# A change to a kernel

A Trainium2 kernel in raw Bass. Each change is traced through the code before it is run; then its result is given, and at the end why.

## The inputs

From the reference program:

~~~python
kernel_name = 'mk_hybrid_d1_jaxref_r8_50ffb7'
~~~

The reference program's inputs, by name, type and shape:

~~~text
L0_attn_a_x: float32 [16, 256, 128]
L0_attn_a_Wq: float32 [128, 128]
L0_attn_a_Wk: float32 [128, 128]
L0_attn_a_Wv: float32 [128, 128]
L0_attn_a_Wo: float32 [128, 128]
L0_attn_a_bo: float32 [128]
L0_attn_a_rel_emb: float32 [32, 16]
L0_attn_b_Wq: float32 [128, 1024]
L0_attn_b_Wkv: float32 [128, 2048]
L0_attn_b_Wout: float32 [1024, 128]
L0_attn_b_bout: float32 [128]
L0_ffn_gate_w: float32 [16, 128]
L0_ffn_Wg: float32 [16, 256, 128]
L0_ffn_Wu: float32 [16, 256, 128]
L0_ffn_Wd: float32 [16, 128, 256]
L0_ffn_Ws_g: float32 [256, 128]
L0_ffn_Ws_u: float32 [256, 128]
L0_ffn_Ws_d: float32 [128, 256]
~~~

## The kernel

This version passes the check below. Parts that the changes do not touch are left out, as marked.

~~~python
import math
from contextlib import ExitStack, contextmanager
import numpy as np
import concourse.bass as bass
from concourse import mybir
F32 = mybir.dt.float32
F32R = mybir.dt.float32r
BF16 = mybir.dt.bfloat16
ALU = mybir.AluOpType
ACT = mybir.ActivationFunctionType
AX = mybir.AxisListType
NB = 16
N = 256
D = 128
# ... lines 15 to 24 left out
def need(eng, sem, value):
    if isinstance(value, int) and value <= 0:
        return
    eng.wait_ge(sem, value)
def values(eng, *terms):
    return [t if isinstance(t, int) else eng.snap(t) for t in terms]
def stats_tiles(nc, dve, chain, x, b, stat, mv, gate):
    for half in range(NH):
# ... lines 33 to 35 left out
    for half in range(NH):
        last = nc.vector.bn_aggr(mv[:, half, :], stat[:, half, :])
# ... lines 38 to 43 left out
def norm_tiles(nc, x, b, mv, rstd, xn):
    for half in range(NH):
        last = nc.vector.tensor_scalar(xn[:, half, :], x[:, 2 * b + half, :], mv[:, half, 0:1],
                                       rstd[:, 1, half:half + 1], ALU.subtract, ALU.mult)
    return last
class Chain:
# ... lines 50 to 54 left out
    def reach(self, n=None):
        self.eng.wait_ge(self.sem, self.base + (self.n if n is None else n))
    def close(self):
        assert self.n == self.links, (self.n, self.links)
def causal_attention(nc, ctx, x, ident, x_in, wq, wk, wv, wo, bo, rel_emb, buckets):
# ... lines 60 to 62 left out
    LT, LP, LN_ = 2, 4, 6
# ... lines 64 to 66 left out
    def sb(name, shape, dt=F32):
        return ctx.enter_context(nc.sbuf_tensor("a_" + name, shape, dt))
    def bank(name):
        return ctx.enter_context(nc.psum_tensor("a_" + name, [128, 512], F32))
# ... lines 71 to 79 left out
    xn = sb("xn", [128, NH, D])
    xt_hi, xt_lo = sb("xt_hi", [128, N], F32R), sb("xt_lo", [128, N], F32R)
# ... lines 82 to 97 left out
    OT, ON, QK, M = bank("OT"), bank("ON"), bank("QK"), bank("M")
    names = ("w_loaded rel_loaded hot_loaded x0_loaded x_loaded bo_loaded w_split dist_done dist_copied dist_stored "
             "bias_loaded v_cleared prep mv veps rstd sc mx ex tr ptv pta ot ots on o of ofs wo x_done xn_r xt xth xtl qk q1 rs q2 q3 kept "
# ... lines 101 to 115 left out
    def real(b):
        return not (isinstance(b, int) and b < 0)
    blk = ctx.enter_context(nc.Block())
    @blk.sync
    def _(sp):
# ... lines 121 to 147 left out
        def iteration(b, par, attend, prep):
            if prep:
# ... lines 150 to 152 left out
    def _(pool):
# ... lines 154 to 165 left out
        def prep(b):
            pool.wait_ge(s["q2"], b + 1)
            if not (isinstance(b, int) and b == 0):
                pool.wait_ge(s["kept"], 96 * b)
            nc.gpsimd.tensor_tensor(part[2][:, :], rest[:, :], part[1][:, :], ALU.subtract).then_inc(s["q3"], 1)
# ... lines 171 to 176 left out
        prep(0)
        def iteration(b, par, attend, pr):
            if pr:
                prep_r(b + 1)
                prep(b + 1)
        stepper(pool, iteration)
    @blk.tensor
    def _(pe):
# ... lines 185 to 187 left out
        nc.tensor.matmul(M[0:H, 0:384], rel[0:33, :], hot[0:33, :], start=True, stop=True).then_inc(s["dist_done"], 1)
        def transpose_x(b):
            pe.wait_ge(s["xn_r"], b + 1)
            if isinstance(b, int) and b == 0:
                pe.wait_ge(s["dist_copied"], 1)
            need(pe, s["x_done"], b - 2)
            for half in range(NH):
                last = nc.tensor.transpose(M[:, 128 * half:128 * half + 128], xn[:, half, :], ident[:, :])
            last.then_inc(s["xt"], 1)
        def project(b):
            pe.wait_ge(s["w_split"], 2)
            pe.wait_ge(s["xtl"], b + 1)
            need(pe, s["rs"], b)
            for side in range(2):
                out = QK[:, N * side:N * side + N]
                nc.tensor.matmul(out, w_hi[:, side, :], xt_hi[:, :], start=True, stop=False)
                nc.tensor.matmul(out, w_hi[:, side, :], xt_lo[:, :], start=False, stop=False)
                last = nc.tensor.matmul(out, w_lo[:, side, :], xt_hi[:, :], start=False, stop=True)
            last.then_inc(s["qk"], 1)
            for half in range(NH):
                out, cols = M[:, D * half:D * half + D], slice(128 * half, 128 * half + 128)
                nc.tensor.matmul(out, xt_hi[:, cols], w_hi[:, 2, :], start=True, stop=False)
                nc.tensor.matmul(out, xt_lo[:, cols], w_hi[:, 2, :], start=False, stop=False)
                last = nc.tensor.matmul(out, xt_hi[:, cols], w_lo[:, 2, :], start=False, stop=True)
            last.then_inc(s["v"], 1)
        def scores(b, par, h):
            if h == 0:
                pe.wait_ge(s["packed"], 16 * NDMA * (b + 1))
            need(pe, s["mx"], H * b + h - 1)
            q, k = qk_pack[0][par][:, h, :], qk_pack[1][par][:, h, :]
            nc.tensor.matmul(S[h % 2][:, 0:128], q[:, 0:128], k[:, 0:128], start=True, stop=True)
            nc.tensor.matmul(S[h % 2][:, 128:384], q[:, 128:256], k[:, :], start=True, stop=True).then_inc(s["sc"], 1)
        def transpose_p(b, h):
# ... lines 221 to 230 left out
            for c in range(3):
                last = nc.tensor.transpose(PT[h % 2][:, TB[c]:TB[c] + 128], prob[h % 4][:, 128 * c:128 * c + 128],
                                           ident[:, :])
# ... lines 234 to 247 left out
        def turn_o(b, j):
            pe.wait_ge(s["ots"], GROUPS * b + j + 1)
            need(pe, s["o"], GROUPS * b + j)
            for half in range(NH):
                last = nc.tensor.transpose(ON[:, 128 * half:128 * half + 128], o_t[:, 128 * half:128 * half + 128],
                                           ident[:, :])
            last.then_inc(s["on"], 1)
        def turn_back(b, free_of):
            pe.wait_ge(s["o"], GROUPS * (b + 1))
            need(pe, s["vs"], free_of)
            for half in range(NH):
                last = nc.tensor.transpose(M[:, 128 * half:128 * half + 128], o[:, half, :], ident[:, :])
            last.then_inc(s["of"], 1)
        def project_out(b):
            pe.wait_ge(s["ofs"], b + 1)
            for half in range(NH):
                last = nc.tensor.matmul(M[:, D * half:D * half + D], of_t[:, 128 * half:128 * half + 128],
# ... lines 265 to 267 left out
        project(0)
        def iteration(b, par, attend, prep):
            for step in range(H if attend else 12):
                if attend:
                    scores(b, par, step)
                n, h = lagged(b, step, LT)
                if real(n) and (attend or step < LT):
                    transpose_p(n, h)
                n, h = lagged(b, step, LP)
                if h % 4 == 3 and real(n) and (attend or step < LP):
                    attend_v(n, par if step >= LP else 1 - par, h // 4)
# ... lines 279 to 281 left out
                if step == 3 and prep:
                    transpose_x(b + 1)
                if step == 5 and prep:
                    project(b + 1)
                if step == 9 and real(b - 1):
                    turn_back(b - 1, b + 2 if prep else 0)
# ... lines 288 to 291 left out
    def _(act):
        def prep_a(b):
            act.wait_ge(s["xt"], b + 1)
            need(act, s["v"], b)
            nc.scalar.copy(xt_hi[:, :], M[:, 0:N]).then_inc(s["xth"], 1)
        def prep_b(b):
            act.wait_ge(s["qk"], b + 1)
            need(act, s["kept"], 96 * b)
            nc.scalar.copy(part[0][:, :], QK[:, :]).then_inc(s["q1"], 1)
        def prep_c(b, par):
            act.wait_ge(s["v"], b + 1)
            if isinstance(b, int) and b == 0:
                act.wait_ge(s["v_cleared"], 2)
            need(act, s["ot"], GROUPS * (b - 1))
            nc.scalar.copy(v_pad[par][:, :, :, 0:DH],
                           M[:, 0:NH * D].rearrange("p (t h r) -> p t h r", t=NH, r=DH)).then_inc(s["vs"], 1)
        def prep_d(b):
            act.wait_ge(s["rs"], b + 1)
            nc.scalar.copy(part[1][:, :], rest[:, :]).then_inc(s["q2"], 1)
        def exps(b, h):
            act.wait_ge(s["mx"], H * b + h + 1)
            nc.scalar.activation(prob[h % 4][:, 0:128], prob[h % 4][:, 0:128], ACT.Exp, bias=shift[:, h % 4, 0:1], scale=-1.0)
            nc.scalar.activation(prob[h % 4][:, 128:384], prob[h % 4][:, 128:384], ACT.Exp, bias=shift[:, h % 4, 1:2],
                                 scale=-1.0).then_inc(s["ex"], 1)
        def copy_p(b, h):
# ... lines 317 to 321 left out
            nc.scalar.copy(prob_t[h % 8][:, :], PT[h % 2][:, 0:384]).then_inc(s["pta"], 1)
        def copy_o(b, j):
            act.wait_ge(s["ot"], GROUPS * b + j + 1)
            need(act, s["on"], GROUPS * b + j)
            nc.scalar.copy(o_t[:, :], OT[:, 0:N]).then_inc(s["ots"], 1)
# ... lines 327 to 330 left out
        def iteration(b, par, attend, prep):
            for step in range(H if attend else 12):
                if attend:
                    exps(b, step)
                n, h = lagged(b, step, LT)
                if ev_act(h) and real(n) and (attend or step < LT):
                    copy_p(n, h)
                n, h = lagged(b, step, LP)
                if h % 4 == 3 and real(n) and (attend or step < LP):
                    copy_o(n, h // 4)
                if prep:
# ... lines 342 to 349 left out
                if step == 9 and real(b - 1):
                    act.wait_ge(s["of"], b)
                    nc.scalar.copy(of_t[:, :], M[:, 0:N]).then_inc(s["ofs"], 1)
        stepper(act, iteration)
    @blk.vector
    def _(dve):
# ... lines 356 to 358 left out
        nc.vector.tensor_tensor(w_lo[:, :, :], w_in[:, 0:3, :], w_hi[:, :, :].bitcast(F32), ALU.subtract).then_inc(s["w_split"], 1)
        dve.wait_ge(s["dist_done"], 1)
        nc.vector.tensor_scalar(dist_bias[:, :], M[0:H, 0:384], 1.0 / SCALE, None, ALU.mult).then_inc(s["dist_copied"], 1)
        dve.wait_ge(s["x0_loaded"], 16)
        def prep_a(b):
            chain = Chain(dve, s["prep"], 3, b)
# ... lines 365 to 367 left out
        def prep_n(b):
            dve.wait_ge(s["rstd"], b + 1)
            need(dve, s["xt"], b)
            norm_tiles(nc, x, b, mv, rstd, xn).then_inc(s["xn_r"], 1)
        def prep_b(b):
            dve.wait_ge(s["xth"], b + 1)
            nc.vector.tensor_tensor(xt_lo[:, :], M[:, 0:N], xt_hi[:, :].bitcast(F32), ALU.subtract).then_inc(s["xtl"], 1)
        def prep_c(b):
            dve.wait_ge(s["q1"], b + 1)
            need(dve, s["q3"], b)
            nc.vector.tensor_tensor(rest[:, :], QK[:, :], part[0][:, :], ALU.subtract).then_inc(s["rs"], 1)
        def copy_and_bias(b, h, cb, ch, attend, copy):
# ... lines 380 to 382 left out
            if copy:
# ... lines 384 to 415 left out
        def iteration(b, par, attend, prep):
            for step in range(H if attend else 12):
                n, h = lagged(b, step, LT)
                copy_and_bias(b, step, n, h, attend, not ev_act(h) and real(n) and (attend or step < LT))
# ... lines 420 to 422 left out
                if prep:
# ... lines 424 to 431 left out
                if step == 11 and real(b - 1):
# ... lines 433 to 435 left out
                    nc.vector.tensor_tensor(x[:, tiles, :], x[:, tiles, :], M[:, 0:N].rearrange("p (t d) -> p t d", t=NH),
# ... lines 437 to 446 left out
def within(b, count):
    return not isinstance(b, int) or 0 <= b < count
def expert_choice_ffn(nc, tag, x, ident, gate_w, wg, wu, wd, ws_g, ws_u, ws_d, slots):
# ... lines 450 to 456 left out
    with ExitStack() as ctx:
        def sb(name, shape, dt=F32):
            return ctx.enter_context(nc.sbuf_tensor(tag + name, shape, dt))
# ... lines 460 to 464 left out
        with ExitStack() as sub:
            normalise_and_share(nc, tag + "s_", sub, x, ident, gate_w, ws_g, ws_u, ws_d, slots, logits, xn_all, slot,
                                E, F, FT, CAP)
        with ExitStack() as sub:
            route(nc, tag + "r_", sub, ident, logits, weight, place, E, CAP, BG, NG)
        with ExitStack() as mid:
# ... lines 471 to 478 left out
            with ExitStack() as sub:
                combine(nc, tag + "c_", sub, x, ident, place, weight, slot, eo_all, E, CAP, NJ)
def normalise_and_share(nc, tag, ctx, x, ident, gate_w, ws_g, ws_u, ws_d, slots, logits, xn_all, slot, E, F, FT, CAP):
    sb = lambda name, shape, dt=F32: ctx.enter_context(nc.sbuf_tensor(tag + name, shape, dt))
    bank = lambda name: ctx.enter_context(nc.psum_tensor(tag + name, [128, 512], F32))
# ... lines 484 to 488 left out
    xn = [sb(f"xn{u}", [128, NH, D]) for u in range(2)]
    xt_hi = [sb(f"xt_hi{u}", [128, N], F32R) for u in range(2)]
    xt_lo = [sb(f"xt_lo{u}", [128, N], F32R) for u in range(2)]
# ... lines 492 to 495 left out
    names = "w_loaded d_loaded split ready mv veps rstd prep xn kept xt xth xtl gu lg lgc gel hid y xadd"
# ... lines 497 to 506 left out
    def _(pool):
# ... lines 508 to 510 left out
        def iteration(it, par):
            if within(it, NB):
                pool.wait_ge(s["mv"], it + 1)
                need(pool, s["xn"], it - 1)
                rstd_tiles(nc, pool, mv[:, par], consts, rstd[:, par], s["veps"], it + 1).then_inc(s["rstd"], 1)
            b = it - 1
            if within(b, NB):
                pool.wait_ge(s["xn"], b + 1)
                nc.gpsimd.tensor_copy(xn_all[:, bass.ds(2 * b, NH), :], xn[1 - par][:, :, :]).then_inc(s["kept"], 1)
# ... lines 520 to 522 left out
    def _(dve):
        dve.wait_ge(s["w_loaded"], 48)
        dve.wait_ge(s["split"], 1)
        nc.vector.tensor_tensor(w_lo[:, :], w_in[:, :], w_hi[:, :].bitcast(F32), ALU.subtract).then_inc(s["split"], 1)
        def iteration(it, par):
            b = it - 2
            if within(b, NB):
                dve.wait_ge(s["xth"], b + 1)
                need(dve, s["lg"], b - 1)
                nc.vector.tensor_tensor(xt_lo[par][:, :], XT[par][:, 0:N], xt_hi[par][:, :].bitcast(F32),
                                        ALU.subtract).then_inc(s["xtl"], 1)
# ... lines 534 to 545 left out
            if within(b, NB):
# ... lines 547 to 549 left out
                norm_tiles(nc, x, b, mv[:, 1 - par], rstd[:, 1 - par], xn[1 - par]).then_inc(s["xn"], 1)
            if within(it, NB):
                chain = Chain(dve, s["prep"], 3, it)
# ... lines 553 to 556 left out
    def _(act):
        act.wait_ge(s["w_loaded"], 48)
        nc.scalar.copy(w_hi[:, :], w_in[:, :]).then_inc(s["split"], 1)
        def iteration(it, par):
            b = it - 1
            if within(b, NB):
                act.wait_ge(s["xt"], b + 1)
                need(act, s["lg"], b - 1)
                nc.scalar.copy(xt_hi[1 - par][:, :], XT[1 - par][:, 0:N]).then_inc(s["xth"], 1)
            b = it - 2
            if within(b, NB):
# ... lines 568 to 572 left out
                nc.scalar.copy(logits[:, :, bass.ds(b, 1), :].rearrange("p t a e -> p t (a e)"),
# ... lines 574 to 576 left out
    def _(pe):
        pe.wait_ge(s["d_loaded"], 32)
        pe.wait_ge(s["split"], 2)
        def iteration(it, par):
            b = it - 1
            if within(b, NB):
                pe.wait_ge(s["xn"], b + 1)
                need(pe, s["xtl"], b - 1)
                for half in range(NH):
                    last = nc.tensor.transpose(XT[1 - par][:, 128 * half:128 * half + 128], xn[1 - par][:, half, :],
                                               ident[:, :])
                last.then_inc(s["xt"], 1)
            b = it - 2
            if within(b, NB):
                pe.wait_ge(s["xtl"], b + 1)
                need(pe, s["hid"], b - 1)
                for bank_, at in ((G[par], 0), (U[par], F)):
                    for t in range(FT):
                        out, cols = bank_[:, N * t:N * t + N], slice(at + 128 * t, at + 128 * t + 128)
                        nc.tensor.matmul(out, w_hi[:, cols], xt_hi[par][:, :], start=True, stop=False)
                        nc.tensor.matmul(out, w_hi[:, cols], xt_lo[par][:, :], start=False, stop=False)
                        last = nc.tensor.matmul(out, w_lo[:, cols], xt_hi[par][:, :], start=False, stop=True)
                last.then_inc(s["gu"], 1)
                need(pe, s["lgc"], b)
                for half in range(NH):
                    out, rows, cols = L[:, E * half:E * half + E], slice(128 * half, 128 * half + 128), slice(2 * F, C)
                    nc.tensor.matmul(out, xt_hi[par][:, rows], w_hi[:, cols], start=True, stop=False)
                    nc.tensor.matmul(out, xt_lo[par][:, rows], w_hi[:, cols], start=False, stop=False)
                    last = nc.tensor.matmul(out, xt_hi[par][:, rows], w_lo[:, cols], start=False, stop=True)
# ... lines 606 to 616 left out
def route(nc, tag, ctx, ident, logits, weight, place, E, CAP, BG, NG):
# ... lines 618 to 634 left out
    def _(pe):
        pe.wait_ge(s["weighed"], 1)
        for g in range(NG):
            for half in range(NH):
                tiles = weight[:, half, BG * g:BG * (g + 1), :].rearrange("p b e -> p (b e)")
                last = nc.tensor.transpose(W[g][:, 128 * half:128 * half + 128], tiles, ident[:, :])
            last.then_inc(s["turned"], 1)
        for g in range(NG):
            pe.wait_ge(s["back"], g + 1)
            for half in range(NH):
                last = nc.tensor.transpose(P[g][:, 128 * half:128 * half + 128], ranked[:, g, 128 * half:128 * half + 128],
                                           ident[:, :])
            last.then_inc(s["turned"], 1)
    @blk.vector
    def _(dve):
# ... lines 650 to 655 left out
        nc.vector.tensor_tensor(low[:, :, :], flat(logits), over(top[:, :]), ALU.subtract).then_inc(s["low"], 1)
# ... lines 657 to 687 left out
def gather(nc, tag, ctx, xn_all, place, slot, xg_hi, xg_lo, E, CAP):
    sb = lambda name, shape, dt=F32: ctx.enter_context(nc.sbuf_tensor(tag + name, shape, dt))
    bank = lambda name: ctx.enter_context(nc.psum_tensor(tag + name, [128, 512], F32))
# ... lines 691 to 698 left out
    def _(pool):
        def iteration(it, par):
            if within(it, NB):
                pool.wait_ge(s["hi"], it + 1)
                need(pool, s["got"], it - 1)
                nc.gpsimd.tensor_tensor(xs_lo[par][:, :, :], xn_all[:, bass.ds(2 * it, NH), :],
                                        xs_hi[par][:, :, :].bitcast(F32), ALU.subtract).then_inc(s["lo"], 1)
        pipelined(pool, iteration, NB, DEPTH, LEAD)
    @blk.scalar
    def _(act):
        def iteration(it, par):
            if within(it, NB):
                need(act, s["got"], it - 1)
                nc.scalar.copy(xs_hi[par][:, :, :], xn_all[:, bass.ds(2 * it, NH), :]).then_inc(s["hi"], 1)
            b = it - 1
            if within(b, NB):
                act.wait_ge(s["got"], b + 1)
                nc.scalar.copy(xg_hi[:, :, bass.ds(b, 1), :].rearrange("p e a c -> p e (a c)"),
# ... lines 717 to 746 left out
def experts(nc, tag, ctx, xg_hi, xg_lo, wg, wu, wd, eo_all, E, F, FT, CAP):
# ... lines 748 to 751 left out
    bank = lambda name: ctx.enter_context(nc.psum_tensor(tag + name, [128, 512], F32))
# ... lines 753 to 772 left out
    def _(sp):
# ... lines 774 to 785 left out
        def iteration(e, u, i):
            if not (isinstance(e, int) and e + 2 >= E):
                load(e + 2, (u + 2) % UNROLL, i + (u + 2) // UNROLL)
            if not (isinstance(e, int) and e == 0):
# ... lines 790 to 806 left out
    def _(act):
        def iteration(e, u, i):
            if within(e, E):
                act.wait_ge(s[f"w_in{u % 2}"], 32 * half_count(e, u, i))
                need(act, s["gu"], FT * (e - 1))
                nc.scalar.copy(w_hi[u % 2][:, :, :], w_in[u % 2][:, :, :]).then_inc(s["w_hi"], 1)
# ... lines 813 to 820 left out
    def _(pool):
        def iteration(e, u, i):
            if within(e, E):
                pool.wait_ge(s["w_hi"], e + 1)
                nc.gpsimd.tensor_tensor(w_lo[u % 2][:, :, :], w_in[u % 2][:, :, :], w_hi[u % 2][:, :, :].bitcast(F32),
                                        ALU.subtract).then_inc(s["w_lo"], 1)
        turns(pool, iteration)
    @blk.vector
    def _(dve):
# ... lines 830 to 834 left out
        def iteration(e, u, i):
            if not (isinstance(e, int) and e == 0):
# ... lines 837 to 841 left out
            if not (isinstance(e, int) and e < 2):
# ... lines 843 to 847 left out
    def _(pe):
# ... lines 849 to 857 left out
        def iteration(e, u, i):
# ... lines 859 to 870 left out
            if not (isinstance(e, int) and e == 0):
                down(e - 1, (u - 1) % UNROLL, i - 1 if u == 0 else i)
        turns(pe, iteration)
def combine(nc, tag, ctx, x, ident, place, weight, slot, eo_all, E, CAP, NJ):
    sb = lambda name, shape, dt=F32: ctx.enter_context(nc.sbuf_tensor(tag + name, shape, dt))
    bank = lambda name: ctx.enter_context(nc.psum_tensor(tag + name, [128, 512], F32))
# ... lines 877 to 913 left out
    def _(act):
        def iteration(it, par):
            b = it - 1
            if within(b, NB):
                act.wait_ge(s["t0"], b + 1)
                need(act, s["y"], b - 1)
                nc.scalar.copy(mix_t[1 - par][:, 0:2, :], T[1 - par][0][:, :].rearrange("p (j s) -> p j s", j=2)).then_inc(s["ta"], 1)
        pipelined(act, iteration, NB, DEPTH, LEAD)
    @blk.tensor
    def _(pe):
        def iteration(it, par):
            if within(it, NB):
                pe.wait_ge(s["mix"], it + 1)
                for k, (freed, signal) in enumerate((("ta", "t0"), ("tv", "t1"))):
                    need(pe, s[freed], it - 1)
                    for j in range(2 * k, 2 * k + 2):
                        for half in range(NH):
                            at = N * (j % 2) + 128 * half
                            last = nc.tensor.transpose(
                                T[par][k][:, at:at + 128],
                                mix[par][:, half, 4 * j:4 * j + 4, :].rearrange("p e c -> p (e c)"), ident[:, :])
                    last.then_inc(s[signal], 1)
            b = it - 1
            if within(b, NB):
                pe.wait_ge(s["ta"], b + 1)
                pe.wait_ge(s["tv"], b + 1)
                need(pe, s["xadd"], b - 1)
                for half in range(NH):
                    for j in range(NJ):
                        rows = eo_all[:, bass.ds(b, 1), j, :].rearrange("p a d -> p (a d)")
                        last = nc.tensor.matmul(Y[1 - par][:, D * half:D * half + D],
                                                mix_t[1 - par][:, j, 128 * half:128 * half + 128], rows,
                                                start=(j == 0), stop=(j == NJ - 1))
                last.then_inc(s["y"], 1)
        pipelined(pe, iteration, NB, DEPTH, LEAD)
def rotary_attention(nc, ctx, x, ident, wqk, wv, wout, bout, cos, sin):
# ... lines 950 to 956 stand in the diff
        return ctx.enter_context(nc.psum_tensor("b_" + name, [128, 512], F32))
    CW = 3 * H * DH
    VC = 2 * H * DH
    w_in, w_hi, w_lo = sb("w_in", [128, CW]), sb("w_hi", [128, CW], F32R), sb("w_lo", [128, CW], F32R)
    w_out = sb("w_out", [128, PAIRS, D])
    b_all = sb("b_all", [128, D])
    turn_c, turn_s = sb("turn_c", [128, W]), sb("turn_s", [128, W])
    stat, mv, rstd = sb("stat", [128, NH, 6]), sb("mv", [128, NH, 2]), sb("rstd", [128, 2, NH])
    gate, consts, ones = sb("gate", [128, 1]), sb("consts", [128, 2]), sb("ones", [128, 1, 1, 1])
    xn = sb("xn", [128, NH, D])
    xt_hi, xt_lo = sb("xt_hi", [128, N], F32R), sb("xt_lo", [128, N], F32R)
    swapped = [sb(f"swapped{u}", [128, W]) for u in range(2)]
    scaled = [sb(f"scaled{u}", [128, W]) for u in range(2)]
    turned = sb("turned", [128, W])
    qk = sb("qk", [128, PAIRS, W])
    v = [sb(f"v{u}", [128, NH, H * DH]) for u in range(2)]
    prob = [sb(f"prob{n}", [128, 2, N]) for n in range(4)]
    prob_t = [sb(f"prob_t{n}", [128, 2, N]) for n in range(4)]
    shift, total, r_sum = sb("shift", [128, 4, 2]), sb("total", [128, 4, 2]), sb("r_sum", [128, 4, 2])
    r_wide = [sb(f"r_wide{u}", [128, NH, 2, DH]) for u in range(2)]
    r_t = sb("r_t", [128, N])
    o_t = sb("o_t", [128, PAIRS, N])
    S, PT = [bank("S0"), bank("S1")], [bank("PT0"), bank("PT1")]
    OT, M, QK, VY = bank("OT"), bank("M"), bank("QK"), bank("VY")
    names = ("w_loaded c_loaded hi split ready prep mv veps rstd xn xb xt xth xtl qkp sw tu qk vp vs "
             "sc mx ex tr pt rc rw nt nts ot o y xadd")
    s = ctx.enter_context(semaphores(nc, "b_", names))
    LOOPS = (NB - 2) // 2
    DRAIN = 10
    def stepper(eng, iteration):
# ... lines 987 to 994 left out
    def due(b, step, lag, attend):
        n, h = lagged(b, step, lag)
        return (n, h) if (not isinstance(n, int) or n >= 0) and (attend or step < lag) else None
    def projecting(b, step, prep):
        if step in (1, 3):
            return (b, PAIRS - 2 + step // 2) if within(b, NB) else None
        if step % 2 and prep:
            return b + 1, step // 2 - 2
        return None
# ... lines 1004 to 1016 left out
    def _(pool):
        nc.gpsimd.memset(consts[:, 0:1], EPS)
        nc.gpsimd.memset(consts[:, 1:2], -0.5)
        nc.gpsimd.memset(ones[:, :, :, :], 1.0).then_inc(s["ready"], 1)
        pool.wait_ge(s["ready"], 1)
        pool.wait_ge(s["c_loaded"], 64)
        def prep_r(b):
            pool.wait_ge(s["mv"], b + 1)
            rstd_tiles(nc, pool, mv, consts, rstd, s["veps"], b + 1).then_inc(s["rstd"], 1)
        def prep_x(b):
            pool.wait_ge(s["xn"], b + 1)
            nc.gpsimd.tensor_tensor(x[:, bass.ds(2 * b, 2), :], x[:, bass.ds(2 * b, 2), :],
                                    b_all[:, :].rearrange("p (a d) -> p a d", a=1).broadcast_to([128, NH, D]),
                                    ALU.add).then_inc(s["xb"], 1)
        def rotate(b, p):
            pool.wait_ge(s["sw"], PAIRS * b + p + 1)
            need(pool, s["qk"], PAIRS * b + p)
            nc.gpsimd.tensor_tensor(turned[:, :], swapped[p % 2][:, :], turn_s[:, :], ALU.mult).then_inc(s["tu"], 1)
            pool.wait_ge(s["tu"], PAIRS * b + p + 1)
            need(pool, s["sc"], H * (b - 1) + 2 * p + 2)
            nc.gpsimd.tensor_tensor(qk[:, p, :], scaled[p % 2][:, :], turned[:, :], ALU.add).then_inc(s["qk"], 1)
        def widen(b, h):
            pool.wait_ge(s["rc"], H * b + h + 1)
            need(pool, s["nt"], PAIRS * b + h // 2 - 1)
            two = r_sum[:, h % 4 - 1:h % 4 + 1, :].rearrange("p h (t a) -> p t h a", a=1)
            nc.gpsimd.tensor_tensor(r_wide[(h // 2) % 2][:, :, :, :], two.broadcast_to([128, NH, 2, DH]),
                                    ones[:, :, :, :].broadcast_to([128, NH, 2, DH]), ALU.mult).then_inc(s["rw"], 1)
        prep_r(0)
        prep_x(0)
        for p in range(PAIRS - 2):
            rotate(0, p)
        def iteration(b, par, attend, prep):
            for step in range(H if attend else DRAIN):
                if (pq := projecting(b, step, prep)) is not None:
                    rotate(*pq)
                if (nh := due(b, step, LT, attend)) is not None and nh[1] % 2:
                    widen(*nh)
                if prep and step == 0:
                    prep_r(b + 1)
                if prep and step == 2:
                    prep_x(b + 1)
        stepper(pool, iteration)
    @blk.tensor
    def _(pe):
        pe.wait_ge(s["c_loaded"], 64)
        pe.wait_ge(s["split"], 1)
        def transpose_x(b):
            pe.wait_ge(s["xn"], b + 1)
            need(pe, s["nts"], PAIRS * (b - 1))
            for half in range(NH):
                last = nc.tensor.transpose(M[:, 128 * half:128 * half + 128], xn[:, half, :], ident[:, :])
            last.then_inc(s["xt"], 1)
        def project(b, p):
            pe.wait_ge(s["xtl"], b + 1)
            need(pe, s["sw"], PAIRS * b + p)
            for k in range(2):
                out, cols = QK[:, N * k:N * k + N], slice(128 * (2 * p + k), 128 * (2 * p + k) + 128)
                nc.tensor.matmul(out, w_hi[:, cols], xt_hi[:, :], start=True, stop=False)
                nc.tensor.matmul(out, w_hi[:, cols], xt_lo[:, :], start=False, stop=False)
                last = nc.tensor.matmul(out, w_lo[:, cols], xt_hi[:, :], start=False, stop=True)
            last.then_inc(s["qkp"], 1)
        def project_v(b, c):
            pe.wait_ge(s["xtl"], b + 1)
            need(pe, s["vs"], 4 * b + c)
            if c == 0:
                need(pe, s["xadd"], b - 1)
            rows = slice(128 * (c // 2), 128 * (c // 2) + 128)
            cols = slice(VC + 512 * (c % 2), VC + 512 * (c % 2) + 512)
            nc.tensor.matmul(VY[:, :], xt_hi[:, rows], w_hi[:, cols], start=True, stop=False)
            nc.tensor.matmul(VY[:, :], xt_lo[:, rows], w_hi[:, cols], start=False, stop=False)
            nc.tensor.matmul(VY[:, :], xt_hi[:, rows], w_lo[:, cols], start=False, stop=True).then_inc(s["vp"], 1)
        def scores(b, h):
            pe.wait_ge(s["qk"], PAIRS * b + h // 2 + 1)
            need(pe, s["ex"], H * b + h - 1)
            rows = slice(DH * (h % 2), DH * (h % 2) + DH)
            q, k = qk[rows, h // 2, 0:N], qk[rows, h // 2, N:W]
            for t in range(NH):
                last = nc.tensor.matmul(S[h % 2][:, N * t:N * t + N], q[:, 128 * t:128 * t + 128], k[:, :],
                                        start=True, stop=True)
            last.then_inc(s["sc"], 1)
        def transpose_p(b, h):
            pe.wait_ge(s["ex"], H * b + h + 1)
            need(pe, s["pt"], H * b + h - 1)
            for t in range(NH):
                for kt in range(NH):
                    last = nc.tensor.transpose(PT[h % 2][:, N * kt + 128 * t:N * kt + 128 * t + 128],
                                               prob[h % 4][:, t, 128 * kt:128 * kt + 128], ident[:, :])
            last.then_inc(s["tr"], 1)
        def attend_v(b, par, p):
            pe.wait_ge(s["pt"], H * b + 2 * p + 2)
            if p == 0:
                pe.wait_ge(s["vs"], 4 * (b + 1))
            need(pe, s["o"], PAIRS * b + p)
            for kt in range(NH):
                for g in range(2):
                    h = 2 * p + g
                    last = nc.tensor.matmul(OT[DH * g:DH * g + DH, 0:N], v[par][:, kt, DH * h:DH * h + DH],
                                            prob_t[h % 4][:, kt, :], start=(kt == 0), stop=(kt == NH - 1))
            last.then_inc(s["ot"], 1)
        def turn_sums(b, p):
            pe.wait_ge(s["rw"], PAIRS * b + p + 1)
            need(pe, s["nts"], PAIRS * b + p)
            if p == 0:
                pe.wait_ge(s["xtl"], min(b + 2, NB) if isinstance(b, int) else b + 2)
            for t in range(NH):
                last = nc.tensor.transpose(M[:, 128 * t:128 * t + 128],
                                           r_wide[p % 2][:, t, :, :].rearrange("p h d -> p (h d)"), ident[:, :])
            last.then_inc(s["nt"], 1)
        def project_out(b):
            pe.wait_ge(s["o"], PAIRS * (b + 1))
            pe.wait_ge(s["vs"], 4 * min(b + 2, NB) if isinstance(b, int) else 4 * (b + 2))
            for half in range(NH):
                for p in range(PAIRS):
                    last = nc.tensor.matmul(VY[:, D * half:D * half + D], o_t[:, p, 128 * half:128 * half + 128],
                                            w_out[:, p, :], start=(p == 0), stop=(p == PAIRS - 1))
            last.then_inc(s["y"], 1)
        transpose_x(0)
        for p in range(PAIRS - 2):
            project(0, p)
        for c in range(4):
            project_v(0, c)
        def iteration(b, par, attend, prep):
            for step in range(H if attend else DRAIN):
                if (pq := projecting(b, step, prep)) is not None:
                    project(*pq)
                if step == X_STEP and prep:
                    transpose_x(b + 1)
                if attend:
                    scores(b, step)
                if (nh := due(b, step, LT, attend)) is not None:
                    transpose_p(*nh)
                if (nh := due(b, step, LP, attend)) is not None and nh[1] % 2:
                    attend_v(nh[0], par if step >= LP else 1 - par, nh[1] // 2)
                if (nh := due(b, step, LO, attend)) is not None and nh[1] % 2:
                    turn_sums(nh[0], nh[1] // 2)
                if step == Y_STEP and not (isinstance(b, int) and b == 0):
                    project_out(b - 1)
                if step in V_STEPS and prep:
                    project_v(b + 1, V_STEPS.index(step))
        stepper(pe, iteration)
    @blk.scalar
    def _(act):
        act.wait_ge(s["w_loaded"], 32)
        nc.scalar.copy(w_hi[:, :], w_in[:, :]).then_inc(s["hi"], 1)
        def prep_t(b):
            act.wait_ge(s["xt"], b + 1)
            need(act, s["qkp"], PAIRS * b)
            need(act, s["vp"], 4 * b)
            nc.scalar.copy(xt_hi[:, :], M[:, 0:N]).then_inc(s["xth"], 1)
        def copy_v(b, par, c):
            act.wait_ge(s["vp"], 4 * b + c + 1)
            need(act, s["ot"], PAIRS * (b - 1))
            nc.scalar.copy(v[par][:, c // 2, 512 * (c % 2):512 * (c % 2) + 512], VY[:, :]).then_inc(s["vs"], 1)
        def exps(b, h):
            act.wait_ge(s["mx"], H * b + h + 1)
            need(act, s["tr"], H * b + h - 3)
            for t in range(NH):
                last = nc.scalar.activation(prob[h % 4][:, t, :], S[h % 2][:, N * t:N * t + N], ACT.Exp,
                                            bias=shift[:, h % 4, t:t + 1], accum_out=total[:, h % 4, t:t + 1])
            last.then_inc(s["ex"], 1)
        def copy_p(b, h):
            act.wait_ge(s["tr"], H * b + h + 1)
            need(act, s["ot"], PAIRS * b + h // 2 - 1)
            nc.scalar.copy(prob_t[h % 4][:, :, :], PT[h % 2][:, :].rearrange("p (k q) -> p k q", k=NH)).then_inc(s["pt"], 1)
        def copy_sums(b, p):
            act.wait_ge(s["nt"], PAIRS * b + p + 1)
            need(act, s["o"], PAIRS * b + p)
            nc.scalar.copy(r_t[:, :], M[:, 0:N]).then_inc(s["nts"], 1)
        prep_t(0)
        for c in range(4):
            copy_v(0, 0, c)
        def iteration(b, par, attend, prep):
            for step in range(H if attend else DRAIN):
                if step == X_STEP and prep:
                    prep_t(b + 1)
                if attend:
                    exps(b, step)
                if (nh := due(b, step, LT, attend)) is not None:
                    copy_p(*nh)
                if (nh := due(b, step, LO, attend)) is not None and nh[1] % 2:
                    copy_sums(nh[0], nh[1] // 2)
                if step in V_STEPS and prep:
                    copy_v(b + 1, 1 - par, V_STEPS.index(step))
        stepper(act, iteration)
    @blk.vector
    def _(dve):
        dve.wait_ge(s["hi"], 1)
        nc.vector.tensor_tensor(w_lo[:, :], w_in[:, :], w_hi[:, :].bitcast(F32), ALU.subtract).then_inc(s["split"], 1)
        dve.wait_ge(s["c_loaded"], 64)
        def prep_a(b):
            chain = Chain(dve, s["prep"], 3, b)
            need(dve, s["xb"], b)
            stats_tiles(nc, dve, chain, x, b, stat, mv, gate).then_inc(s["mv"], 1)
            chain.close()
        def prep_n(b):
            dve.wait_ge(s["rstd"], b + 1)
            need(dve, s["xt"], b)
            norm_tiles(nc, x, b, mv, rstd, xn).then_inc(s["xn"], 1)
        def prep_b(b):
            dve.wait_ge(s["xth"], b + 1)
            nc.vector.tensor_tensor(xt_lo[:, :], M[:, 0:N], xt_hi[:, :].bitcast(F32), ALU.subtract).then_inc(s["xtl"], 1)
        def rotate(b, p):
            dve.wait_ge(s["qkp"], PAIRS * b + p + 1)
            need(dve, s["qk"], PAIRS * b + p - 1)
            nc.vector.tensor_tensor(scaled[p % 2][:, :], QK[:, :], turn_c[:, :], ALU.mult)
            nc.vector.stream_shuffle(swapped[p % 2][:, :], QK[:, :], [i ^ 1 for i in range(32)]).then_inc(s["sw"], 1)
        def greatest(b, h):
            dve.wait_ge(s["sc"], H * b + h + 1)
            need(dve, s["ex"], H * b + h - 3)
            nc.vector.tensor_reduce(shift[:, h % 4, :], S[h % 2][:, :].rearrange("p (t k) -> p t k", t=NH), AX.X,
                                    ALU.max, negate=True).then_inc(s["mx"], 1)
        def inverse(b, h):
            dve.wait_ge(s["ex"], H * b + h + 1)
            need(dve, s["rw"], PAIRS * b + h // 2 - 1)
            nc.vector.reciprocal(r_sum[:, h % 4, :], total[:, h % 4, :]).then_inc(s["rc"], 1)
        def normalise(b, p):
            dve.wait_ge(s["ot"], PAIRS * b + p + 1)
            dve.wait_ge(s["nts"], PAIRS * b + p + 1)
            if p == 0:
                need(dve, s["y"], b)
            nc.vector.tensor_tensor(o_t[:, p, :], OT[:, 0:N], r_t[:, :], ALU.mult).then_inc(s["o"], 1)
        prep_a(0)
        prep_n(0)
        prep_b(0)
        for p in range(PAIRS - 2):
            rotate(0, p)
        def iteration(b, par, attend, prep):
            for step in range(H if attend else DRAIN):
                if attend:
                    greatest(b, step)
                if (pq := projecting(b, step, prep)) is not None:
                    rotate(*pq)
                if step == X_STEP and prep:
                    prep_b(b + 1)
                if (nh := due(b, step, LT, attend)) is not None:
                    inverse(*nh)
                if (nh := due(b, step, LO, attend)) is not None and nh[1] % 2:
                    normalise(nh[0], nh[1] // 2)
                if step == Y_STEP and not (isinstance(b, int) and b == 0):
                    dve.wait_ge(s["y"], b)
                    dve.wait_ge(s["xb"], b)
                    tiles = bass.ds(2 * (b - 1), 2)
                    nc.vector.tensor_tensor(x[:, tiles, :], x[:, tiles, :], VY[:, 0:N].rearrange("p (t d) -> p t d", t=NH),
                                            ALU.add).then_inc(s["xadd"], 1)
                if prep and step == 0:
                    prep_a(b + 1)
                if prep and step == 2:
                    prep_n(b + 1)
        stepper(dve, iteration)
def distance_buckets():
    hot = np.zeros((33, 384), np.float32)
    for u in range(384):
        n = 127 - u + 128
        if n < 0:
            hot[32, u] = 1.0
        elif n < 16:
            hot[n, u] = 1.0
        else:
            hot[min(16 + int(math.log(n / 16) / math.log(8) * 16 + 1e-9), 31), u] = 1.0
    return hot
def load_constants(nc, x, x_in, ident, ident_in, with_x):
    with nc.semaphore("ident_loaded") as loaded, nc.Block() as blk:
        @blk.sync
        def _(sp):
            sp.dma_start(ident[:, :], ident_in).then_inc(loaded, 16)
            if with_x:
                sp.dma_start(x[:, :, :], x_in.rearrange("b (t p) d -> p (b t) d", p=128)).then_inc(loaded, 16)
            sp.wait_ge(loaded, 32 if with_x else 16)
def store(nc, x, out):
    with nc.semaphore("stored") as stored, nc.Block() as blk:
# ... lines 1287 to 1290 left out
def build(nc, t, out, parts=("a", "f1", "b", "f2")):
    with ExitStack() as top:
        x = top.enter_context(nc.sbuf_tensor("tokens", [128, NT, D], F32))
        ident = top.enter_context(nc.sbuf_tensor("identity", [128, 128], F32))
        load_constants(nc, x, t["x"], ident, t["ident"], parts[0] != "a")
        for part in parts:
            if part == "a":
                with ExitStack() as ctx:
                    causal_attention(nc, ctx, x, ident, t["x"], t["a_wq"], t["a_wk"], t["a_wv"], t["a_wo"], t["a_bo"],
                                     t["rel_emb"], t["buckets"])
            elif part == "b":
                with ExitStack() as ctx:
                    rotary_attention(nc, ctx, x, ident, t["b_wqk"], t["b_wv"], t["b_wout"], t["b_bout"], t["cos"], t["sin"])
            else:
                expert_choice_ffn(nc, part + "_", x, ident, t["gate_w"], t["wg"], t["wu"], t["wd"], t["ws_g"], t["ws_u"],
# ... lines 1306 to 1317 left out
def constants():
    cos, sin = rotation()
    return {"ident": np.eye(128, dtype=np.float32), "buckets": distance_buckets(), "cos": cos, "sin": sin,
# ... lines 1321 to 1341 left out
~~~

## The check

Each version is built for the chip and then run in the instruction-level simulator with its race detector on. The run must end, and the outputs must be finite and agree with the reference within bounds. A version can fail by a data race, a semaphore race, a deadlock, NaN or inf, wrong values, a read of memory that it has not written, or a refusal by the build. The simulator fills memory that was never written with NaN and refuses most reads of bytes that still belong to an earlier tile.

## Change 1, to the kernel above

~~~diff
--- before.py
+++ after.py
@@ -950,7 +950,7 @@
     H, DH = 16, 64
     PAIRS = H // 2
     W = 2 * N
-    LT, LP, LO = 2, 3, 4
+    LT, LP, LO = 2, 4, 6
     def sb(name, shape, dt=F32):
         return ctx.enter_context(nc.sbuf_tensor("b_" + name, shape, dt))
     def bank(name):
~~~

### Trace

1. The diff has one hunk. In `rotary_attention`, `LT, LP, LO = 2, 3, 4` becomes `2, 4, 6`. `LT` keeps its value. `LP` places `attend_v` on the tensor queue (bank `OT`, `prob_t`, semaphore `ot`). `LO` places `turn_sums` (tensor, bank `M`, `nt`), `copy_sums` (scalar, `r_t`, `nts`) and `normalise` (vector, `o_t`, `o`). No buffer, shape or wait is edited.

2. Which steps do the calls land on? The body of `lagged` is left out. Its use `attend or step < lag`, with `par if step >= LP else 1 - par`, shows head `step - lag` of the same batch once `step >= lag`, and the previous batch's tail below that. For batch 0, `nh[1] % 2` selects odd heads:
   - `attend_v` for pair p has head 2p+1. It moves from step 2p+4 to step 2p+5.
   - `turn_sums`, `copy_sums` and `normalise` for pair p move from step 2p+5 to step 2p+7.

3. Are the slots still deep enough? `prob_t[h % 4]` has four slots. `copy_p(0, 4)` runs at scalar step 6 and waits `ot` >= 4//2 - 1 = 1, which `attend_v` of pair 0 gives at tensor step 5. `copy_p(0, 6)` at step 8 waits `ot` >= 2, from pair 1 at step 7. The waits guard reuse, so no overwrite follows from the longer lag, provided pair 1 runs.

4. `r_sum` and `total`: `inverse` stays at lag `LT`. `total[:, h % 4]` is rewritten by `exps(h)` after `mx` reaches h+1. `greatest(h)` stands two steps after `inverse(h - 4)` on the vector queue, whose order is strict FIFO by the Trainium skill's page on the tensor engine. That page's queue order is unaltered by this hunk. `r_wide[p % 2]` is guarded by `need(pool, s["nt"], PAIRS * b + h // 2 - 1)`: pair 2 needs `nt` >= 1.

5. Tensor queue, batch 0, step 5: `attend_v` for pair 0 waits `pt` >= 2 and `vs` >= 4, and `need(pe, s["o"], PAIRS * b + p)` has value 0 and returns. `copy_p(0, 0)` and `copy_p(0, 1)` stand at scalar steps 2 and 3, and their `ot` values are not positive. The four `copy_v(0, 0, c)` calls stand before the loop. `ot` reaches 1.

6. Tensor queue, step 7: `attend_v` is called with head 7 - 4 = 3, pair 1. It waits `o` >= 1, since `OT` is one bank that pair 0's `normalise` must have read. Who raises `o` to 1? Only `normalise(0, 0)`, at vector step 7. It carries `dve.wait_ge(s["nts"], PAIRS * b + p + 1)`, so `nts` >= 1.

7. Who raises `nts` to 1? `copy_sums(0, 0)` at scalar step 7, after `act.wait_ge(s["nt"], PAIRS * b + p + 1)`, so `nt` >= 1. Who raises `nt`? `turn_sums(0, 0)`, for head 7 - 6 = 1, on the tensor queue at step 7. In the step's body its `if` stands after the one for `attend_v`:
   `attend_v(nh[0], par if step >= LP ...)` and then `turn_sums(nh[0], nh[1] // 2)`.
   The tensor queue therefore waits at `o` >= 1 for an increment that depends on an instruction behind that wait.

8. Can the tensor queue pass that wait? The skill's tensor-engine page allows only LDWEIGHTS to be pulled ahead; matmuls start and complete in program order. `turn_sums` is a transpose, which that page describes as a matmul with `transpose_mode` on, and it also sits behind its own waits. No other printed line increments `o`, `nts` or `nt`. The cycle is closed: `o` -> `nts` -> `nt` -> tensor queue -> `o`.

9. Comparison with the old numbers: `attend_v` of pair 1 stood at step 6 and `turn_sums` of pair 0 at step 5, one step earlier, so `o` could reach 1. In general pair p needs `turn_sums(p - 1)`, at 2p+3 against 2p+4 before. Now both are at 2p+5, with the wrong order inside the step. A middle trip, p = 4, puts both at step 13, and the last, p = 7, both at step 19, which is step 3 of the next trip.

10. Remaining places: the tail's step 5 is below `DRAIN = 10`, so the drain is long enough. `transpose_x` shares `M` with `turn_sums` and waits `nts` >= `PAIRS * (b - 1)`. `X_STEP` is left out, so its effect there stays open, but it could at most stall sooner. No unguarded access was found on the way to step 7, as every reuse of `OT`, `M`, `r_t` and `prob_t` keeps its wait.

11. The forecast is a hang in part "b", at the first batch's step 7 if not before. It holds on every schedule, because it rests on program order inside one queue. Races come second, as no printed wait was loosened.

Verdict before the run: it deadlocks (chance of passing: 2 in 100).

### Result

The version deadlocked.

~~~text
DeadlockException: Deadlock detected!
simulate(): machine quiescent with 24 timeline(s) still parked — deadlock:
  Core 0: DVE waits for ACT, ACT waits for PE, PE waits for DVE.
  The program has branches, so an instruction said to be still to come may never run.
  Core 0: DVE is stuck at I-7878 (TensorTensor, kernel.py:1237): b_nts (Sem129) is 0 and must be >= 1. ACT I-7076 (TensorCopy, kernel.py:1184) would add 1, but ACT is stuck at it; 31 more instructions would add to it.
  Core 0: ACT is stuck at I-7076 (TensorCopy, kernel.py:1184): b_nt (Sem128) is 0 and must be >= 1. PE I-5648 (Matmult, kernel.py:1122) would add 1, but comes 6 instructions after I-5641, where PE is stuck; 31 more instructions would add to 
~~~

## Why change 1 failed

Another version passed the same check. Against the failing version (the hunks that bear on the fault; 5 others are left out):

~~~diff
--- before.py
+++ after.py
@@ -950,7 +950,7 @@
     H, DH = 16, 64
     PAIRS = H // 2
     W = 2 * N
-    LT, LP, LO = 2, 4, 6
+    LT, LS, LP, LO = 2, 4, 5, 6
     def sb(name, shape, dt=F32):
         return ctx.enter_context(nc.sbuf_tensor("b_" + name, shape, dt))
     def bank(name):
@@ -1062,9 +1062,9 @@
         pe.wait_ge(s["split"], 1)
         def transpose_x(b):
             pe.wait_ge(s["xn"], b + 1)
-            need(pe, s["nts"], PAIRS * (b - 1))
+            need(pe, s["sw"], PAIRS * b)
             for half in range(NH):
-                last = nc.tensor.transpose(M[:, 128 * half:128 * half + 128], xn[:, half, :], ident[:, :])
+                last = nc.tensor.transpose(QK[:, 128 * half:128 * half + 128], xn[:, half, :], ident[:, :])
             last.then_inc(s["xt"], 1)
         def project(b, p):
             pe.wait_ge(s["xtl"], b + 1)
@@ -1137,20 +1135,20 @@
             project_v(0, c)
         def iteration(b, par, attend, prep):
             for step in range(H if attend else DRAIN):
-                if (pq := projecting(b, step, prep)) is not None:
-                    project(*pq)
+                if attend:
+                    scores(b, step)
                 if step == X_STEP and prep:
                     transpose_x(b + 1)
-                if attend:
-                    scores(b, step)
                 if (nh := due(b, step, LT, attend)) is not None:
                     transpose_p(*nh)
                 if (nh := due(b, step, LP, attend)) is not None and nh[1] % 2:
                     attend_v(nh[0], par if step >= LP else 1 - par, nh[1] // 2)
-                if (nh := due(b, step, LO, attend)) is not None and nh[1] % 2:
+                if (nh := due(b, step, LS, attend)) is not None and nh[1] % 2:
                     turn_sums(nh[0], nh[1] // 2)
                 if step == Y_STEP and not (isinstance(b, int) and b == 0):
                     project_out(b - 1)
+                if (pq := projecting(b, step, prep)) is not None:
+                    project(*pq)
                 if step in V_STEPS and prep:
                     project_v(b + 1, V_STEPS.index(step))
         stepper(pe, iteration)
@@ -1187,13 +1185,13 @@
             copy_v(0, 0, c)
         def iteration(b, par, attend, prep):
             for step in range(H if attend else DRAIN):
+                if attend:
+                    exps(b, step)
                 if step == X_STEP and prep:
                     prep_t(b + 1)
-                if attend:
-                    exps(b, step)
                 if (nh := due(b, step, LT, attend)) is not None:
                     copy_p(*nh)
-                if (nh := due(b, step, LO, attend)) is not None and nh[1] % 2:
+                if (nh := due(b, step, LS, attend)) is not None and nh[1] % 2:
                     copy_sums(nh[0], nh[1] // 2)
                 if step in V_STEPS and prep:
                     copy_v(b + 1, 1 - par, V_STEPS.index(step))
~~~

The tensor queue blocks behind work that only it can start. With `LT, LP, LO = 2, 4, 6`, batch 0 at step 7 issues `attend_v` for pair 1 (head 3) and then `turn_sums` for pair 0 (head 1). `attend_v` waits `need(pe, s["o"], PAIRS * b + p)`, that is `o` >= 1. Only `normalise(0, 0)` supplies it, after `nts` >= 1 from `copy_sums`, which waits `nt` >= 1 from `turn_sums(0, 0)`.

The message shows DVE at `b_nts` = 0, ACT at `b_nt` = 0, and the Matmult that would raise `b_nt` coming after the instruction where PE is stuck. The PE line is cut off; its wait is likely `o` >= 1.

In the passing kernel, lags 3 and 4 put `turn_sums(p - 1)` at step 2p+3 and `attend_v(p)` at 2p+4. The repair's `LS` = 4 and `LP` = 5 give 2p+3 and 2p+6, with `normalise(p - 1)` at 2p+5, and `copy_sums` follows `LS`. This cures the cycle.

The rule comes from the code's waits plus the tensor-engine page: matmuls stay in program order and only LDWEIGHTS is pulled ahead. A chip would hang too (not run).

The trace in hindsight. Steps 6 to 8 decided it, and the message confirms their chain on `nts` and `nt`. Step 10 is false on `X_STEP`: "it could at most stall sooner". In trip 0, `transpose_x(1)` needs `nts` >= 0, so it cannot stall there on that wait. Its value was also bounded by printed lines: `project(b + 1, 0)` runs at step 5 before `transpose_x` in the body and waits `xtl`, so `X_STEP` is at most 4. Trip 1's `transpose_x(2)` then needs `nts` >= 8, while pair 7's `turn_sums` now falls at step 5 of that trip: a second, later cycle (not run). The passing version lacks it: `transpose_x` uses `QK` and waits `sw`. Step 2 inferred the left-out `lagged`; the message fits that reading.

To carry over. When pipeline lags in a multi-engine loop change, recompute for each pair the step and the position within the step of every call in a wait chain that leaves a queue and returns to it. Include calls from the previous trip that wrap into the next one.
